# Query and key stack expansion: full-height selector matmuls over an overlapped selector table

A Trainium2 kernel in raw Bass, reviewed for correctness before it was run.

## The reference

~~~python
import numpy as np
import jax
import jax.numpy as jnp
def _softmax(x, axis=-1):
    return jax.nn.softmax(x, axis=axis)
def _gelu(x):
    return jax.nn.gelu(x, approximate=True)
def _silu(x):
    return jax.nn.silu(x)
def _sigmoid(x):
    return jax.nn.sigmoid(x)
def _layernorm(x, axis=-1, eps=1e-05):
    m = jnp.mean(x, axis=axis, keepdims=True)
    v = jnp.var(x, axis=axis, keepdims=True)
    return (x - m) / jnp.sqrt(v + eps)
def _scatter_add(tgt, idx, src, axis=0):
    return tgt.at[idx].add(src)
def _segment_sum(src, seg, n):
    return jax.ops.segment_sum(src, seg, n)
kernel_name = 'mk_decoder_postln_d1_seqx_r4_f511cb'
def setup_inputs(seed: int=0):
    np.random.seed(seed)
    _w = jnp.asarray
    def _rec_inputs():
        import jax
        import jax.numpy as jnp
        _rk = jax.random.key(seed)
        x = -0.0002928 + 1 * jax.random.normal(jax.random.fold_in(_rk, 1), (16, 256, 256), jnp.float32)
        _lenS = 256 - jax.random.randint(jax.random.fold_in(_rk, 7), (16,), 0, max(1, 256 // 4) + 1, jnp.int32)
        _lenS2 = 256 - jax.random.randint(jax.random.fold_in(_rk, 8), (16,), 0, max(1, 256 // 4) + 1, jnp.int32)
        _ctx_1024P = jax.random.normal(jax.random.fold_in(_rk, 11), (16, 16, 256), jnp.float32)
        _ctx_1024c = jax.random.dirichlet(jax.random.fold_in(_rk, 511), 0.3 * jnp.ones((16,), jnp.float32), (16, 256))
        _ctx_1024t = jnp.einsum('bsk,bkd->bsd', _ctx_1024c, _ctx_1024P)
        _ctx_1024t = _ctx_1024t * jax.lax.rsqrt(jnp.mean(jnp.square(_ctx_1024t)) + 1e-12) * 0.953939
        ctx_1024 = -1.39393e-06 + 0.999914 * (_ctx_1024t + 0.3 * jax.random.normal(jax.random.fold_in(_rk, 611), (16, 256, 256), jnp.float32))
        return (x, ctx_1024)
    x, ctx_1024 = _rec_inputs()
    def _L0_attn_setup():
        import jax, jax.numpy as jnp
        import numpy as np
        N_HEADS = 16
        D_MODEL = 256
        SEQ_LEN = 512
        BATCH = 4
        key = jax.random.key(seed)
        k1, k2, k3 = jax.random.split(key, 3)
        std = 1.0 / np.sqrt(D_MODEL)
        x = jax.random.normal(k1, (BATCH, SEQ_LEN, D_MODEL), dtype=jnp.float32)
        w_qkv = std * jax.random.normal(k2, (D_MODEL, 3 * D_MODEL), dtype=jnp.float32)
        w_o = std * jax.random.normal(k3, (D_MODEL, D_MODEL), dtype=jnp.float32)
        return {'x': x, 'w_qkv': w_qkv, 'w_o': w_o}
    _L0_attn_all = _L0_attn_setup()
    _L0_attn_in = {k: v for k, v in _L0_attn_all.items() if k in ('w_qkv', 'w_o')}
    del _L0_attn_all
    def _L0_xattn_setup():
        import jax, jax.numpy as jnp
        import numpy as np
        DIM = 256
        NUM_HEADS = 16
        HEAD_DIM = DIM // NUM_HEADS
        key = jax.random.key(seed)
        ks = jax.random.split(key, 11)
        B, N, C = (2, 512, DIM)
        s = 1.0 / np.sqrt(C)
        inp = {'q': jax.random.normal(ks[0], (B, N, C), jnp.float32), 'k': jax.random.normal(ks[1], (B, N, C), jnp.float32), 'v': jax.random.normal(ks[2], (B, N, C), jnp.float32), 'Wq': jax.random.normal(ks[3], (C, C), jnp.float32) * s, 'bq': jnp.zeros((C,), jnp.float32), 'Wk': jax.random.normal(ks[4], (C, C), jnp.float32) * s, 'bk': jnp.zeros((C,), jnp.float32), 'Wv': jax.random.normal(ks[5], (C, C), jnp.float32) * s, 'bv': jnp.zeros((C,), jnp.float32), 'Wo': jax.random.normal(ks[6], (C, C), jnp.float32) * s, 'bo': jnp.zeros((C,), jnp.float32)}
        return inp
    _L0_xattn_all = _L0_xattn_setup()
    _L0_xattn_in = {k: v for k, v in _L0_xattn_all.items() if k in ('Wq', 'bq', 'Wk', 'bk', 'Wv', 'bv', 'Wo', 'bo')}
    del _L0_xattn_all
    def _L0_ffn_setup():
        import jax, jax.numpy as jnp
        import numpy as np
        DIM = 256
        HIDDEN = 768
        SCALE = 1.0 / 127.0
        def _dequant(w_int, dtype):
            return w_int.astype(dtype) * jnp.asarray(SCALE, dtype)
        key = jax.random.key(seed)
        k_x, k_g, k_u, k_d = jax.random.split(key, 4)
        x = jax.random.normal(k_x, (4, 512, DIM), dtype=jnp.float32)
        w_gate = jax.random.randint(k_g, (HIDDEN, DIM), -127, 128, dtype=jnp.int32)
        w_up = jax.random.randint(k_u, (HIDDEN, DIM), -127, 128, dtype=jnp.int32)
        w_down = jax.random.randint(k_d, (DIM, HIDDEN), -127, 128, dtype=jnp.int32)
        return {'x': x, 'w_gate': w_gate, 'w_up': w_up, 'w_down': w_down}
    _L0_ffn_all = _L0_ffn_setup()
    _L0_ffn_in = {k: v for k, v in _L0_ffn_all.items() if k in ('w_gate', 'w_up', 'w_down')}
    del _L0_ffn_all
    return {'x': x, 'ctx_1024': ctx_1024, 'L0_attn_w_qkv': _L0_attn_in['w_qkv'], 'L0_attn_w_o': _L0_attn_in['w_o'], 'L0_xattn_Wq': _L0_xattn_in['Wq'], 'L0_xattn_bq': _L0_xattn_in['bq'], 'L0_xattn_Wk': _L0_xattn_in['Wk'], 'L0_xattn_bk': _L0_xattn_in['bk'], 'L0_xattn_Wv': _L0_xattn_in['Wv'], 'L0_xattn_bv': _L0_xattn_in['bv'], 'L0_xattn_Wo': _L0_xattn_in['Wo'], 'L0_xattn_bo': _L0_xattn_in['bo'], 'L0_ffn_w_gate': _L0_ffn_in['w_gate'], 'L0_ffn_w_up': _L0_ffn_in['w_up'], 'L0_ffn_w_down': _L0_ffn_in['w_down']}
def reference(x, ctx_1024, L0_attn_w_qkv, L0_attn_w_o, L0_xattn_Wq, L0_xattn_bq, L0_xattn_Wk, L0_xattn_bk, L0_xattn_Wv, L0_xattn_bv, L0_xattn_Wo, L0_xattn_bo, L0_ffn_w_gate, L0_ffn_w_up, L0_ffn_w_down):
    import jax
    import jax.numpy as jnp
    def _L0_attn_ref(x, w_qkv, w_o):
        import jax, jax.numpy as jnp
        import numpy as np
        N_HEADS = 16
        D_MODEL = 256
        SEQ_LEN = 512
        BATCH = 4
        *lead, seq_len, d_model = x.shape
        head_dim = d_model // N_HEADS
        qkv = x @ w_qkv
        qkv = qkv.reshape(*qkv.shape[:-1], N_HEADS, 3 * head_dim)
        qkv = jnp.einsum('...Thd->...hTd', qkv)
        q, k, v = jnp.split(qkv, 3, axis=-1)
        scores = jnp.einsum('...hqd,...hkd->...hqk', q, k) / np.sqrt(d_model).astype(x.dtype)
        causal = jnp.tri(seq_len, dtype=bool)
        scores = jnp.where(causal, scores, jnp.asarray(-1e+30, dtype=scores.dtype))
        attn = jax.nn.softmax(scores, axis=-1)
        out = jnp.einsum('...hqk,...hkd->...qhd', attn, v)
        out = out.reshape(*out.shape[:-2], d_model)
        return out @ w_o
    def _L0_xattn_ref(q, k, v, Wq, bq, Wk, bk, Wv, bv, Wo, bo):
        import jax, jax.numpy as jnp
        import numpy as np
        DIM = 256
        NUM_HEADS = 16
        HEAD_DIM = DIM // NUM_HEADS
        B, Nq, C = q.shape
        Nkv = k.shape[1]
        H, D = (NUM_HEADS, HEAD_DIM)
        qh = (q @ Wq.T + bq).reshape(B, Nq, H, D).transpose(0, 2, 1, 3)
        kh = (k @ Wk.T + bk).reshape(B, Nkv, H, D).transpose(0, 2, 1, 3)
        vh = (v @ Wv.T + bv).reshape(B, Nkv, H, D).transpose(0, 2, 1, 3)
        scale = D ** (-0.5)
        attn = jax.nn.softmax(jnp.einsum('bhqd,bhkd->bhqk', qh, kh) * scale, axis=-1)
        out = jnp.einsum('bhqk,bhkd->bhqd', attn, vh)
        out = out.transpose(0, 2, 1, 3).reshape(B, Nq, C)
        return out @ Wo.T + bo
    def _L0_ffn_ref(x, w_gate, w_up, w_down):
        import jax, jax.numpy as jnp
        import numpy as np
        DIM = 256
        HIDDEN = 768
        SCALE = 1.0 / 127.0
        def _dequant(w_int, dtype):
            return w_int.astype(dtype) * jnp.asarray(SCALE, dtype)
        wg = _dequant(w_gate, x.dtype)
        wu = _dequant(w_up, x.dtype)
        wd = _dequant(w_down, x.dtype)
        gate = jnp.einsum('bsd,hd->bsh', x, wg)
        up = jnp.einsum('bsd,hd->bsh', x, wu)
        h = jax.nn.silu(gate) * up
        return jnp.einsum('bsh,dh->bsd', h, wd)
    x = _layernorm(x + _L0_attn_ref(x, L0_attn_w_qkv, L0_attn_w_o), axis=-1)
    x = _layernorm(x + _L0_xattn_ref(x, ctx_1024, ctx_1024, L0_xattn_Wq, L0_xattn_bq, L0_xattn_Wk, L0_xattn_bk, L0_xattn_Wv, L0_xattn_bv, L0_xattn_Wo, L0_xattn_bo), axis=-1)
    x = _layernorm(x + _L0_ffn_ref(x, L0_ffn_w_gate, L0_ffn_w_up, L0_ffn_w_down), axis=-1)
    return x
_drawn_inputs = setup_inputs
def setup_inputs(seed=0):
    import zlib
    import numpy as np
    out = dict(_drawn_inputs(seed))
    spreads = {'L0_xattn_bq': (0.0, 0.277),
     'L0_xattn_bk': (0.0, 0.8),
     'L0_xattn_bv': (0.0, 0.1),
     'L0_xattn_bo': (0.0, 0.1)}
    factors = {}
    for name, (base, spread) in spreads.items():
        noise = np.random.default_rng([zlib.crc32(name.encode()), seed]).standard_normal(out[name].shape)
        drawn = base * np.exp(spread * noise) if base else spread * noise
        out[name] = jnp.asarray(drawn.astype(out[name].dtype))
    for name, factor in factors.items():
        out[name] = (out[name] * factor).astype(out[name].dtype)
    return out
~~~

## The kernel before

This version passed the check below.

Parts that the change does not touch are left out, as marked.

~~~python
from contextlib import ExitStack
import concourse.bass as bass
from concourse import mybir
P = 128
SEQS, SEQ, D = 16, 256, 256
HEADS, HD = 16, 16
HIDDEN = 768
GROUP = 2
TOK = GROUP * SEQ
TT = TOK // P
GROUPS = SEQS // GROUP
DK = D // P
HK = HIDDEN // P
PAIRS = HEADS // 2
SLOT = P // 2
MAX_ROW = 3 * HD
VW = 32
EPS = 1e-5
MASKED = -1e30
QSCALE = 1.0 / 127.0
SELF_SCALE = 1.0 / 16.0
CROSS_SCALE = 1.0 / 4.0
WEIGHTS = ["sq", "sk", "sv", "so", "cq", "ck", "cv", "co"]
PROBS = 6
SCORE_LEAD = 22
WEIGH_LAG = 2
STAGES = {"c0": 0, "c1": 1, "s0": 2, "s1": 3}
X_SIDE = ([("transpose", "x", 0), ("transpose", "x", 1), ("project", "sq", 0), ("project", "sq", 1), ("value", "sv", 0)]
          + [("stack", "sq", t) for t in range(PAIRS)]
          + [("project", "sk", 0), ("project", "sk", 1), ("value", "sv", 1)]
          + [("stack", "sk", t) for t in range(PAIRS)])
X1_SIDE = ([("transpose", "x1", 0), ("transpose", "x1", 1), ("project", "cq", 0), ("project", "cq", 1)]
           + [("stack", "cq", t) for t in range(PAIRS)])
CTX_SIDE = [("transpose", "ctx", 0), ("transpose", "ctx", 1), ("project", "ck", 0), ("project", "ck", 1),
            ("value", "cv", 0), ("value", "cv", 1)]
CTX_STACKS = [("stack", "ck", t) for t in range(PAIRS)]
FFN = [("transpose", "x2", 0), ("transpose", "x2", 1)]
for _k in range(HK):
    FFN += [("gate", "", _k), ("up", "", _k)] + ([("split", "", _k - 1)] if _k else [])
FFN += [("split", "", HK - 1)]
DOWN = [("down", "", 0), ("down", "", 1), ("norm", "y0", 0), ("norm", "y1", 0)]
FREE = ("split", "norm")
def attention_steps(stages, early, late):
# ... lines 44 to 47 left out
    for n in range(total + SCORE_LEAD + WEIGH_LAG + 8):
# ... lines 49 to 74 left out
        elif late and late_from is not None and n >= late_from:
            steps.append(late.pop(0))
            while late and late[0][0] in FREE:
                steps.append(late.pop(0))
    return steps + late
PROLOGUE = X_SIDE + attention_steps(["s0", "s1"], [], CTX_SIDE + CTX_STACKS)
BODY = X1_SIDE + attention_steps(["c0", "c1", "s0", "s1"], X_SIDE, FFN + DOWN + CTX_SIDE + CTX_STACKS)
EPILOGUE = X1_SIDE + attention_steps(["c0", "c1"], [], FFN + DOWN)
def drained_by(step):
    kind, what, n = step
    if kind == "stack":
        return "act" if what[0] == "s" or n % 2 == 0 else "dve"
    return "act" if (kind, what) == ("value", "sv") else "dve"
def signals(step):
# ... lines 89 to 93 left out
    if kind in ("transpose", "project", "turn", "gate"):
        out["high"] = 1
    if kind == "scores":
        out["scores"] = out["row_max"] = 1
    if kind == "maxima":
        out["max_sent"] = 32
        out["neg_max"] = 2 if what[0] == "s" else 0
    if kind == "exps":
        out["logits"] = out["exps"] = 1
        out["masked"] = 1 if what[0] == "s" else 0
    if kind == "weigh" and n % 2 == 1:
        out["summed"] = out["unweighed"] = 1
# ... lines 106 to 117 left out
    if (kind, n) == ("transpose", 0) and what in ("x", "ctx"):
        out["loaded_" + what] = 16
    return out
NAMES = sorted({name for table in (BODY, EPILOGUE) for step in table for name in signals(step)})
class Tally:
# ... lines 123 to 132 left out
    def now(self, name):
        return self.start[name] + self.local[name]
    def passed(self, step):
        for name, n in signals(step).items():
            self.local[name] += n
            self.marks[step, name] = self.now(name)
    def after(self, step, name):
        return self.marks.get((step, name), self.start[name])
    def slot(self, name):
        return self.local[name] % 2
def wait_for(eng, sem, value):
    if not (isinstance(value, int) and value <= 0):
        eng.wait_ge(sem, value)
def decoder_layer(nc, x, ctx_in, weights, w_gate_up, w_down, bias_qk, bias_vo, selectors, ident_in, mask_in, out):
    f32, f32r, bf16, i32 = mybir.dt.float32, mybir.dt.float32r, mybir.dt.bfloat16, mybir.dt.int32
    ALU, ACT, AX = mybir.AluOpType, mybir.ActivationFunctionType, mybir.AxisListType.X
    stack = ExitStack()
    with stack:
        def sb(name, shape, dt=f32):
            return stack.enter_context(nc.sbuf_tensor(name, shape, dt))
        w_hi = sb("w_hi", [P, len(WEIGHTS), DK, D], f32r)
        w_lo = sb("w_lo", [P, len(WEIGHTS), DK, D], f32r)
        gate_up = sb("gate_up", [P, 2, DK, HIDDEN], f32r)
        down_w = sb("down_w", [P, HK, D], f32r)
        select = sb("select", [P, 4, P], f32r)
        ident = sb("ident", [P, P])
        ident_bf = sb("ident_bf", [P, P], bf16)
        causal = sb("causal", [P, P], bf16)
        b_qk = sb("b_qk", [P, 5])
        b_vo = sb("b_vo", [P, 2, D])
        half = sb("half", [P, 2])
        x_in = sb("x_in", [P, TT, D])
        ctx = sb("ctx", [P, TT, D])
        r1 = sb("r1", [P, TT, D])
        x1 = sb("x1", [P, TT, D])
        r2 = sb("r2", [P, TT, D])
        t_hi = sb("t_hi", [P, DK, TOK], f32r)
        t_lo = sb("t_lo", [P, DK, TOK], f32r)
        p_hi = sb("p_hi", [P, DK, TOK], f32r)
        p_lo = sb("p_lo", [P, DK, TOK], f32r)
        stacks = {w: sb("stack_" + w, [P, PAIRS, TOK], f32r) for w in ("sq", "sk", "cq", "ck")}
        h_hi, h_lo = stacks["cq"], stacks["ck"]
        values = {w: sb("values_" + w, [P, TT, HEADS, VW]) for w in ("sv", "cv")}
        row_max = sb("row_max", [P, 2, 3, HEADS])
        neg_max = sb("neg_max", [P, 2, 2, HEADS])
        max_t = sb("max_t", [HEADS, SEQ], f32r)
# ... lines 179 to 191 left out
        general = stack.enter_context(nc.psum_tensor("general", [P, 2, 512], f32))
        score = stack.enter_context(nc.psum_tensor("score", [P, 2, 512], f32))
        logit = stack.enter_context(nc.psum_tensor("logit", [P, 2, 512], f32))
        summed = stack.enter_context(nc.psum_tensor("summed", [P, 2, 512], f32))
        sem = {name: stack.enter_context(nc.semaphore(name)) for name in NAMES}
        consts_in = stack.enter_context(nc.semaphore("consts_in"))
        staged = [stack.enter_context(nc.semaphore(f"staged{n}")) for n in range(6)]
        unstaged = stack.enter_context(nc.semaphore("unstaged"))
        prepared = stack.enter_context(nc.semaphore("prepared"))
        waited = stack.enter_context(nc.semaphore("waited"))
        lot_hi = stack.enter_context(nc.semaphore("lot_hi"))
        block = stack.enter_context(nc.Block())
        def group_rows(dram, g):
            return dram.rearrange("(g t p) d -> g p t d", t=TT, p=P)[g]
        def feature_bias(what, j):
            return {"cq": b_qk[:, j:j + 1], "ck": b_qk[:, 2 + j:3 + j]}.get(what, 0.0)
        def head_index(h):
            return (h % 2) * PAIRS + h // 2
        def apart(eng):
            eng.sem_inc(waited, 1)
        def tables(eng, tally, walk):
            walk(PROLOGUE, 0, None)
            with eng.Fori(0, GROUPS - 1) as i:
                tally.enter(i)
                walk(BODY, i + 1, i)
            tally.enter(GROUPS - 1)
            walk(EPILOGUE, None, GROUPS - 1)
        stage = [values["sv"][:].rearrange("p a b c -> p (a b c)"), values["cv"][:].rearrange("p a b c -> p (a b c)")]
        LOTS = [(weights[:, 0:2048], 2048, f32), (weights[:, 2048:4096], 2048, f32), (w_gate_up[:, 0:1536], 1536, i32),
                (w_gate_up[:, 1536:3072], 1536, i32), (w_down, 1536, i32), (selectors, 4 * P, f32)]
        @block.sync
        def _(sp):
            for dst, src in ((ident, ident_in), (probs[:, 0, 0:P], mask_in), (b_qk, bias_qk), (b_vo, bias_vo)):
                sp.dma_start(dst[:], src).then_inc(consts_in, 16)
            for n, (src, cols, dt) in enumerate(LOTS):
                if n >= 2:
                    sp.wait_ge(unstaged, n - 1)
                sp.dma_start(stage[n % 2][:, 0:cols].bitcast(dt), src).then_inc(staged[n], 16)
            tally = Tally()
            sp.sem_inc(sem["stored"], 1)
            sp.dma_start(x_in[:], group_rows(x, 0)).then_inc(sem["loaded_x"], 16)
            sp.dma_start(ctx[:], group_rows(ctx_in, 0)).then_inc(sem["loaded_ctx"], 16)
            def walk(steps, front, back):
                for step in steps:
                    kind, what, n = step
                    if (kind, what, n) == ("transpose", "x", 1):
                        sp.wait_ge(sem["made"], tally.now("made") + 1)
                        apart(sp)
                        sp.wait_ge(sem["residual_x"], tally.now("residual_x"))
                        apart(sp)
                        sp.dma_start(x_in[:], group_rows(x, (front + 1) % GROUPS)).then_inc(sem["loaded_x"], 16)
# ... lines 243 to 246 left out
                    if kind == "maxima":
# ... lines 248 to 250 left out
                        for s in range(2):
                            row = s * SLOT + MAX_ROW
                            sp.dma_start(q[row:row + 1, :, b * SEQ:(b + 1) * SEQ].bitcast(f32),
                                         max_t[s * PAIRS:(s + 1) * PAIRS, :].bitcast(f32)).then_inc(sem["max_sent"], 16)
# ... lines 255 to 263 left out
            sp.wait_ge(sem["stored"], tally.now("stored") + 1)
        @block.tensor
        def _(pe):
            pe.wait_ge(consts_in, 64)
            pe.wait_ge(prepared, 1)
            tally = Tally()
            def split_matmuls(dst, lhs, rhs):
                terms = [(l, r, k) for k in range(DK) for l, r in ((lhs[0], rhs[0]), (lhs[1], rhs[0]), (lhs[0], rhs[1]))]
                for n, (l, r, k) in enumerate(terms):
                    last = nc.tensor.matmul(dst, l(k), r(k), start=(n == 0), stop=(n == len(terms) - 1))
                return last
            def walk(steps, front, back):
                drains = []
                for step in steps:
# ... lines 278 to 287 left out
                    if kind == "transpose":
                        src = {"x": x_in, "x1": x1, "ctx": ctx, "x2": r2}[what]
                        if what in ("x", "ctx"):
                            name = "loaded_" + what
                            pe.wait_ge(sem[name], tally.now(name) + (16 if n == 0 else 0))
                        else:
                            pe.wait_ge(sem[what], tally.now(what))
                        for tt in range(TT):
                            last = nc.tensor.transpose(bank[:, tt * P:(tt + 1) * P], src[:, tt, n * P:(n + 1) * P], ident[:])
                        last.then_inc(sem["made"], 1)
                    if kind in ("project", "value"):
                        src = {"sq": "x", "sk": "x", "sv": "x", "cq": "x1", "ck": "ctx", "cv": "ctx"}[what]
                        pe.wait_ge(sem["drained_dve"], tally.after(("transpose", src, 1), "drained_dve"))
                        w = WEIGHTS.index(what)
                        if kind == "project":
                            cols = slice(n * P, (n + 1) * P)
                            last = split_matmuls(bank,
                                                 [lambda k, w_=w_: w_[:, w, k, cols] for w_ in (w_hi, w_lo)],
                                                 [lambda k, t_=t_: t_[:, k, :] for t_ in (t_hi, t_lo)])
                        else:
                            for m in range(2):
                                tok = slice((2 * n + m) * P, (2 * n + m + 1) * P)
                                last = split_matmuls(bank[:, m * D:(m + 1) * D],
                                                     [lambda k, t_=t_: t_[:, k, tok] for t_ in (t_hi, t_lo)],
                                                     [lambda k, w_=w_: w_[:, w, k, :] for w_ in (w_hi, w_lo)])
                        last.then_inc(sem["made"], 1)
                    if kind == "stack":
                        j = n // 4
                        pe.wait_ge(sem["drained_dve"], tally.after(("project", what, j), "drained_dve"))
                        which = 0 if what[1] == "q" else 2
                        pair = slice(32 * (n % 4), 32 * (n % 4 + 1))
                        nc.tensor.matmul(bank, select[pair, which, :], p_hi[pair, j, :], start=True, stop=False)
                        nc.tensor.matmul(bank, select[pair, which + 1, :], p_lo[pair, j, :],
                                         start=False, stop=True).then_inc(sem["made"], 1)
                    if kind == "scores":
                        b, rows, t = int(what[1]), slice((n % 2) * SLOT, (n % 2 + 1) * SLOT), n // 2
                        q, k = stacks[what[0] + "q"], stacks[what[0] + "k"]
                        base = b * SEQ
                        if n < 2 * PAIRS:
                            for w in ("q", "k"):
                                made = ("stack", what[0] + w, t)
                                by = "drained_" + drained_by(made)
                                pe.wait_ge(sem[by], tally.after(made, by))
                        wait_for(pe, sem["row_max"], tally.now("row_max") - 1)
                        bank = score[:, tally.slot("scores"), :]
                        if what[0] == "c":
                            for qt in range(2):
                                last = nc.tensor.matmul(bank[:, qt * SEQ:(qt + 1) * SEQ], q[rows, t, base + qt * P:base + (qt + 1) * P],
                                                        k[rows, t, base:base + SEQ], start=True, stop=True)
                        else:
                            nc.tensor.matmul(bank[:, 0:P], q[rows, t, base:base + P], k[rows, t, base:base + P],
                                             start=True, stop=False, skip_group_check=True)
                            nc.tensor.matmul(bank[:, P:3 * P], q[rows, t, base + P:base + 2 * P], k[rows, t, base:base + SEQ],
                                             start=False, stop=False, skip_group_check=True)
                            diagonal = bank[:, 0:4 * P].rearrange("p (a b c) -> p a b c", a=2, b=2)[:, :, 0, :]
                            last = nc.tensor.matmul(diagonal, ident_bf[:], causal[:].unsqueeze(1).broadcast_to([P, 2, P]),
                                                    start=False, stop=True, skip_group_check=True)
                        last.then_inc(sem["scores"], 1)
                    if kind == "maxima":
                        if what[0] == "s":
                            pe.wait_ge(sem["neg_max"], tally.now("neg_max") + 2)
                        else:
                            pe.wait_ge(sem["row_max"], tally.after(("scores", what, HEADS - 1), "row_max"))
                        for qt in range(2):
                            last = nc.tensor.transpose(bank[0:HEADS, qt * P:(qt + 1) * P], neg_max[:, STAGES[what] % 2, qt, :], ident[:])
                        last.then_inc(sem["made"], 1)
                    if kind == "exps":
                        b, rows, t = int(what[1]), slice((n % 2) * SLOT, (n % 2 + 1) * SLOT), n // 2
                        q, k = stacks[what[0] + "q"], stacks[what[0] + "k"]
                        base = b * SEQ
# ... lines 358 to 360 left out
                        bank = logit[:, tally.slot("logits"), :]
                        nc.tensor.matmul(bank[:, 0:SEQ], k[rows, t, base:base + P], q[rows, t, base:base + SEQ], start=True, stop=True)
                        if what[0] == "c":
                            last = nc.tensor.matmul(bank[:, SEQ:2 * SEQ], k[rows, t, base + P:base + 2 * P], q[rows, t, base:base + SEQ],
                                                    start=True, stop=True)
                        else:
                            last = nc.tensor.matmul(bank[:, SEQ:SEQ + P], k[rows, t, base + P:base + 2 * P],
                                                    q[rows, t, base + P:base + 2 * P], start=True, stop=True)
                        last.then_inc(sem["logits"], 1)
                    if kind == "weigh":
                        b, v = int(what[1]), values[what[0] + "v"]
                        if n == 0:
                            for part in range(2):
                                made = ("value", what[0] + "v", part)
                                by = "drained_" + drained_by(made)
                                pe.wait_ge(sem[by], tally.after(made, by))
                        ready = "masked" if what[0] == "s" else "exps"
                        pe.wait_ge(sem[ready], tally.after(("exps", what, 4 * n + 3), ready))
                        if n % 2 == 0:
                            wait_for(pe, sem["unweighed"], tally.now("unweighed") - 1)
                        for kt in range(2):
                            first_q = P if (kt == 1 and what[0] == "s") else 0
                            for c in range(4):
                                width = SEQ - first_q
                                last = nc.tensor.matmul(summed[c * 32:(c + 1) * 32, n // 2, (n % 2) * SEQ + first_q:(n % 2 + 1) * SEQ],
                                                        v[:, 2 * b + kt, 4 * n + c, :],
                                                        probs[:, probs_slot[what, 4 * n + c], kt * SEQ:kt * SEQ + width],
                                                        start=(kt == 0), stop=(kt == 1), skip_group_check=True)
                        if n % 2 == 1:
                            last.then_inc(sem["summed"], 1)
# ... lines 391 to 433 left out
        def _(act):
# ... lines 435 to 437 left out
            def walk(steps, front, back):
                for step in steps:
                    kind, what, n = step
                    bank = general[:, tally.slot("made"), :]
                    if kind in ("transpose", "project", "turn"):
                        act.wait_ge(sem["made"], tally.now("made") + 1)
                        if kind == "turn":
                            nc.scalar.activation(o_hi[:].rearrange("p k t -> p (k t)"), bank, ACT.Identity).then_inc(sem["high"], 1)
                        elif kind == "transpose":
                            nc.scalar.activation(t_hi[:, n, :], bank, ACT.Identity).then_inc(sem["high"], 1)
                        else:
                            nc.scalar.activation(p_hi[:, n, :], bank, ACT.Identity,
                                                 bias=feature_bias(what, n)).then_inc(sem["high"], 1)
                    if kind == "stack" and drained_by(step) == "act":
                        act.wait_ge(sem["made"], tally.now("made") + 1)
                        nc.scalar.activation(stacks[what][:, n, :], bank, ACT.Identity,
                                             bias=b_qk[:, 4:5] if what[1] == "k" else 0.0).then_inc(sem["drained_act"], 1)
                    if (kind, what) == ("value", "sv"):
                        act.wait_ge(sem["made"], tally.now("made") + 1)
                        nc.scalar.copy(values["sv"][:, 2 * n:2 * n + 2, :, 0:HD],
                                       bank.rearrange("p (t h d) -> p t h d", t=2, h=HEADS)).then_inc(sem["drained_act"], 1)
                    if kind == "exps":
                        width = 2 * SEQ if what[0] == "c" else SEQ + P
                        act.wait_ge(sem["logits"], tally.now("logits") + 1)
                        nc.scalar.activation(probs[:, tally.local["exps"] % PROBS, 0:width], logit[:, tally.slot("logits"), 0:width], ACT.Exp,
                                             scale=CROSS_SCALE if what[0] == "c" else SELF_SCALE).then_inc(sem["exps"], 1)
                    if kind == "weigh" and n % 2 == 1:
                        act.wait_ge(sem["summed"], tally.now("summed") + 1)
                        nc.scalar.copy(o_un[:, n - 1:n + 1, :],
                                       summed[:, n // 2, :].rearrange("p (g q) -> p g q", g=2)).then_inc(sem["unweighed"], 1)
                    if kind == "gate":
                        act.wait_ge(sem["made"], tally.now("made") + 1)
                        nc.scalar.activation(tanh[:, n % 2, :], bank, ACT.Tanh, scale=0.5 * QSCALE).then_inc(sem["high"], 1)
                    if kind == "split":
                        act.wait_ge(sem["drained_dve"], tally.after(("up", "", n), "drained_dve"))
                        nc.scalar.copy(h_hi[:, n, :], hidden[:, n % 2, :]).then_inc(sem["hidden_high"], 1)
                    tally.passed(step)
            tables(act, tally, walk)
        @block.vector
        def _(dve):
            dve.wait_ge(consts_in, 64)
            nc.vector.tensor_copy(ident_bf[:], ident[:])
            nc.vector.tensor_copy(causal[:], probs[:, 0, 0:P])
            nc.vector.memset(half[:], -0.5)
            w_hi2, w_lo2 = (w[:].rearrange("p a b c -> p (a b c)") for w in (w_hi, w_lo))
            gate_up2 = gate_up[:].rearrange("p a b c -> p (a b c)")
            for n, (_, cols, dt) in enumerate(LOTS):
                dve.wait_ge(staged[n], 16)
                src = stage[n % 2][:, 0:cols].bitcast(dt)
                if n < 2:
                    part = slice(n * cols, (n + 1) * cols)
                    nc.vector.tensor_copy(w_hi2[:, part], src).then_inc(lot_hi, 1)
                    dve.wait_ge(lot_hi, n + 1)
                    nc.vector.tensor_tensor(w_lo2[:, part], src, w_hi2[:, part].bitcast(f32), ALU.subtract).then_inc(unstaged, 1)
                else:
                    dst = [gate_up2[:, 0:1536], gate_up2[:, 1536:3072], down_w[:].rearrange("p k d -> p (k d)"),
                           select[:].rearrange("p a b -> p (a b)")][n - 2]
                    nc.vector.tensor_copy(dst, src).then_inc(unstaged, 1)
            dve.wait_ge(unstaged, len(LOTS))
            for n, w in enumerate(("sv", "cv")):
                nc.vector.memset(values[w][:, :, :, HD + 1:VW], 0.0)
                last = nc.vector.memset(values[w][:, :, :, HD:HD + 1], 1.0)
            last.then_inc(prepared, 1)
            tally = Tally()
            def own(ins):
                own_done[0] += 1
                ins.then_inc(sem["dve_own"], 1)
                dve.wait_ge(sem["dve_own"], tally.now("dve_own") + own_done[0])
            own_done = [0]
            def normalise_stats(rows, which, first):
                for m in range(2):
                    last = nc.vector.bn_stats(bn[:, m, :], rows[:, first + m, :])
                    if m == 1:
                        own(last)
                        apart(dve)
                for m in range(2):
                    last = nc.vector.bn_aggr(norms[which][:, first + m, :], bn[:, m, :])
                    last.then_inc(sem["stats"], 1)
            def walk(steps, front, back):
                for step in steps:
# ... lines 518 to 523 left out
                    if kind in ("transpose", "project", "turn"):
                        dve.wait_ge(sem["high"], tally.now("high") + 1)
                        if kind == "turn":
                            nc.vector.tensor_tensor(o_lo[:].rearrange("p k t -> p (k t)"), bank,
                                                    o_hi[:].rearrange("p k t -> p (k t)").bitcast(f32), ALU.subtract).then_inc(sem["drained_dve"], 1)
                        elif kind == "transpose":
                            nc.vector.tensor_tensor(t_lo[:, n, :], bank, t_hi[:, n, :].bitcast(f32), ALU.subtract).then_inc(sem["drained_dve"], 1)
                        else:
                            nc.vector.scalar_tensor_tensor(out=p_lo[:, n, :], in0=bank, scalar=feature_bias(what, n),
                                                           in1=p_hi[:, n, :].bitcast(f32), op0=ALU.add,
                                                           op1=ALU.subtract).then_inc(sem["drained_dve"], 1)
                    if kind == "stack" and mine:
                        if what[1] == "k":
                            ins = nc.vector.tensor_scalar(stacks[what][:, n, :], bank, b_qk[:, 4:5], None, ALU.add)
                        else:
                            ins = nc.vector.tensor_copy(stacks[what][:, n, :], bank)
                        ins.then_inc(sem["drained_dve"], 1)
                    if (kind, what) == ("value", "cv"):
                        nc.vector.tensor_tensor(values["cv"][:, 2 * n:2 * n + 2, :, 0:HD],
                                                bank.rearrange("p (t h d) -> p t h d", t=2, h=HEADS),
                                                b_vo[:, 0, :].rearrange("p (h d) -> p h d", h=HEADS).unsqueeze(1).broadcast_to([P, 2, HEADS, HD]),
                                                ALU.add).then_inc(sem["drained_dve"], 1)
                    if kind == "scores":
                        dve.wait_ge(sem["scores"], tally.now("scores") + 1)
                        bank, at, par = score[:, tally.slot("scores"), :], head_index(n), STAGES[what] % 2
                        if what[0] == "c":
                            nc.vector.tensor_reduce(neg_max[:, par, :, at], bank.rearrange("p (t k) -> p t k", t=2), AX, ALU.max,
                                                    negate=True).then_inc(sem["row_max"], 1)
                        else:
                            nc.vector.tensor_reduce(row_max[:, par, :, at], bank[:, 0:3 * P].rearrange("p (t k) -> p t k", t=3), AX,
                                                    ALU.max, negate=True).then_inc(sem["row_max"], 1)
                    if kind == "maxima":
                        par = STAGES[what] % 2
# ... lines 557 to 564 left out
                    if kind == "normalise":
                        heads = bank.rearrange("p (h c) -> p h c", c=VW)
                        own(nc.vector.reciprocal(inv[:, n, :], heads[:, :, HD]))
                        nc.vector.tensor_tensor(o_tok[:, n, :].rearrange("p (h d) -> p h d", d=HD), heads[:, :, 0:HD],
                                                inv[:, n, :].unsqueeze(2).broadcast_to([P, HEADS, HD]), ALU.mult).then_inc(sem["drained_dve"], 1)
                    if kind == "output":
                        b, which = int(what[1]), "x1" if what[0] == "s" else "x2"
# ... lines 572 to 579 left out
                    if kind == "gate":
                        if n >= 1:
                            dve.wait_ge(sem["drained_dve"], tally.after(("up", "", n - 1), "drained_dve"))
                        dve.wait_ge(sem["high"], tally.now("high") + 1)
                        nc.vector.scalar_tensor_tensor(out=gated[:], in0=tanh[:, n % 2, :], scalar=1.0, in1=bank,
                                                       op0=ALU.add, op1=ALU.mult).then_inc(sem["drained_dve"], 1)
# ... lines 586 to 596 left out
                    if kind == "norm":
                        dst, rows, which = {"s": (x1, r1, "x1"), "c": (r2, r2, "x2"), "y": (r2, r2, "y")}[what[0]]
                        made = ("down", "", int(what[1])) if what[0] == "y" else ("output", what, 0)
                        dve.wait_ge(sem["rstd"], tally.after(made, "rstd"))
                        for t in range(2 * int(what[1]), 2 * int(what[1]) + 2):
                            nc.vector.tensor_scalar(dst[:, t, :], rows[:, t, :], norms[which][:, t, 0:1], rstds[which][:, t:t + 1],
                                                    ALU.subtract, ALU.mult).then_inc(sem[which], 1)
                    tally.passed(step)
            tables(dve, tally, walk)
        @block.gpsimd
        def _(pool):
# ... lines 608 to 614 left out
            own_done = [0]
            def inverse_deviation(which, first):
                pool.wait_ge(sem["stats"], tally.now("stats") + 2)
                apart(pool)
                v, two = ve[which], slice(first, first + 2)
                own(nc.gpsimd.tensor_scalar(v[:, two], norms[which][:, two, 1], EPS, None, ALU.add))
                nc.gpsimd.tensor_tensor(rstds[which][:, two], v[:, two], half[:], ALU.pow).then_inc(sem["rstd"], 1)
            def walk(steps, front, back):
                for step in steps:
# ... lines 624 to 634 left out
                        nc.gpsimd.tensor_tensor(r2[:], x1[:], b_vo[:, 1, :].unsqueeze(1).broadcast_to([P, TT, D]),
                                                ALU.add).then_inc(sem["residual_x1"], 1)
                    if kind == "exps" and what[0] == "s":
                        pool.wait_ge(sem["exps"], tally.now("exps") + 1)
                        apart(pool)
                        blocks = probs[:, tally.local["exps"] % PROBS, :].rearrange("p (a b) -> p a b", a=2)[:, :, 0:P]
                        nc.gpsimd.affine_select(out=blocks, in_=blocks, compare_op=ALU.is_ge, fill=0.0, base=0,
                                                pattern=[[0, 2], [1, P]], channel_multiplier=-1).then_inc(sem["masked"], 1)
                    if kind == "output":
                        inverse_deviation("x1" if what[0] == "s" else "x2", 2 * int(what[1]))
                    if kind == "down":
                        inverse_deviation("y", 2 * n)
                    if kind == "split":
                        pool.wait_ge(sem["hidden_high"], tally.now("hidden_high") + 1)
                        apart(pool)
                        nc.gpsimd.tensor_tensor(h_lo[:, n, :], hidden[:, n % 2, :], h_hi[:, n, :].bitcast(f32),
                                                ALU.subtract).then_inc(sem["hidden"], 1)
                    tally.passed(step)
            tables(pool, tally, walk)
def _constants():
    import numpy as np
    places = {0: (0, 2), 1: (1,), 2: (0, 1), 3: (2,)}
    sel = np.zeros((P, 4, P), np.float32)
    for which, blocks in places.items():
        for head in range(P // HD):
            for d in range(HD):
                for blk in blocks:
                    sel[head * HD + d, which, head % 2 * SLOT + blk * HD + d] = 1.0
    row = np.arange(P)
    mask = np.where(row[None, :] > row[:, None], MASKED, 0.0).astype(np.float32)
    one_row = (row % SLOT == MAX_ROW).astype(np.float32)[:, None]
    return sel.reshape(P, -1), np.eye(P, dtype=np.float32), mask, one_row
def kernel(**inputs):
    import numpy as np
    import concourse.bacc as _bacc
    from concourse import mybir as _mybir
    from concourse.bass_utils import run_bass_kernel_spmd as _run
    a = {name: np.asarray(v) for name, v in inputs.items()}
    def rows(w):
        return w.reshape(-1, P, w.shape[1]).transpose(1, 0, 2)
    qkv = a["L0_attn_w_qkv"].reshape(D, HEADS, 3, HD).transpose(2, 0, 1, 3).reshape(3, D, D)
    mats = [qkv[0], qkv[1], qkv[2], a["L0_attn_w_o"]] + [a["L0_xattn_W" + n].T for n in "qkvo"]
    weights = np.stack([rows(m) for m in mats], 1).reshape(P, -1)
    gate_up = np.stack([rows(a["L0_ffn_w_gate"].T), rows(a["L0_ffn_w_up"].T)], 1).reshape(P, -1)
    down = rows(a["L0_ffn_w_down"].T).reshape(P, -1)
    sel, eye, mask, one_row = _constants()
    bias_qk = np.concatenate([a["L0_xattn_bq"].reshape(2, P).T, a["L0_xattn_bk"].reshape(2, P).T, one_row], 1)
    bias_vo = np.broadcast_to(np.stack([a["L0_xattn_bv"], a["L0_xattn_bo"]])[None], (P, 2, D))
    laid = {"x": a["x"].reshape(SEQS * SEQ, D), "ctx": a["ctx_1024"].reshape(SEQS * SEQ, D), "weights": weights,
            "gate_up": gate_up, "down": down, "bias_qk": bias_qk, "bias_vo": bias_vo, "selectors": sel, "ident": eye, "mask": mask}
    nc = _bacc.Bacc("TRN2", target_bir_lowering=False, num_devices=1)
    nc.disable_value_cache = True
    arrays, args = {}, []
    for name, value in laid.items():
        value = np.ascontiguousarray(value)
        arrays[name + "_dram"] = value
        args.append(nc.dram_tensor(name + "_dram", value.shape, _mybir.dt.from_np(value.dtype), kind="ExternalInput").ap())
    y = nc.dram_tensor("y_dram", (SEQS * SEQ, D), _mybir.dt.float32, kind="ExternalOutput").ap()
    decoder_layer(nc, *args, y)
    r = _run(nc, [arrays], core_ids=[0])
    return r.results[0]["y_dram"].reshape(SEQS, SEQ, D)
~~~

## The change

Each stack step spreads a pair of heads from `p_hi` and `p_lo` into 64-row slots, so that one score matmul sums the hi·hi, hi·lo and lo·hi products. The new version contracts over all 128 partitions instead of a 32-row strip, with a separate 128-column selector window for each pair. To keep the table small, the block order becomes q = [hi, hi, lo] and k = [lo, hi, hi], so that the q and k windows read the same ones at shifted starts. The table takes 1072 columns, and its staging lot, SBUF tensor and host constant change to match.

~~~diff
--- before.py
+++ after.py
@@ -14,8 +14,10 @@
 PAIRS = HEADS // 2
 SLOT = P // 2
 MAX_ROW = 3 * HD
 VW = 32
+SELECT_AT = {("q", "hi"): HD, ("k", "hi"): 0, ("q", "lo"): 4 * P + HD, ("k", "lo"): 4 * P + 3 * HD}
+SELECTS = 8 * P + 3 * HD
 EPS = 1e-5
 MASKED = -1e30
 QSCALE = 1.0 / 127.0
 SELF_SCALE = 1.0 / 16.0
@@ -153,9 +155,9 @@
         w_hi = sb("w_hi", [P, len(WEIGHTS), DK, D], f32r)
         w_lo = sb("w_lo", [P, len(WEIGHTS), DK, D], f32r)
         gate_up = sb("gate_up", [P, 2, DK, HIDDEN], f32r)
         down_w = sb("down_w", [P, HK, D], f32r)
-        select = sb("select", [P, 4, P], f32r)
+        select = sb("select", [P, SELECTS], f32r)
         ident = sb("ident", [P, P])
         ident_bf = sb("ident_bf", [P, P], bf16)
         causal = sb("causal", [P, P], bf16)
         b_qk = sb("b_qk", [P, 5])
@@ -217,9 +219,9 @@
             tally.enter(GROUPS - 1)
             walk(EPILOGUE, None, GROUPS - 1)
         stage = [values["sv"][:].rearrange("p a b c -> p (a b c)"), values["cv"][:].rearrange("p a b c -> p (a b c)")]
         LOTS = [(weights[:, 0:2048], 2048, f32), (weights[:, 2048:4096], 2048, f32), (w_gate_up[:, 0:1536], 1536, i32),
-                (w_gate_up[:, 1536:3072], 1536, i32), (w_down, 1536, i32), (selectors, 4 * P, f32)]
+                (w_gate_up[:, 1536:3072], 1536, i32), (w_down, 1536, i32), (selectors, SELECTS, f32)]
         @block.sync
         def _(sp):
             for dst, src in ((ident, ident_in), (probs[:, 0, 0:P], mask_in), (b_qk, bias_qk), (b_vo, bias_vo)):
                 sp.dma_start(dst[:], src).then_inc(consts_in, 16)
@@ -313,12 +315,11 @@
                         last.then_inc(sem["made"], 1)
                     if kind == "stack":
                         j = n // 4
                         pe.wait_ge(sem["drained_dve"], tally.after(("project", what, j), "drained_dve"))
-                        which = 0 if what[1] == "q" else 2
-                        pair = slice(32 * (n % 4), 32 * (n % 4 + 1))
-                        nc.tensor.matmul(bank, select[pair, which, :], p_hi[pair, j, :], start=True, stop=False)
-                        nc.tensor.matmul(bank, select[pair, which + 1, :], p_lo[pair, j, :],
+                        high, low = (SELECT_AT[what[1], part] + P * (n % 4) for part in ("hi", "lo"))
+                        nc.tensor.matmul(bank, select[:, high:high + P], p_hi[:, j, :], start=True, stop=False)
+                        nc.tensor.matmul(bank, select[:, low:low + P], p_lo[:, j, :],
                                          start=False, stop=True).then_inc(sem["made"], 1)
                     if kind == "scores":
                         b, rows, t = int(what[1]), slice((n % 2) * SLOT, (n % 2 + 1) * SLOT), n // 2
                         q, k = stacks[what[0] + "q"], stacks[what[0] + "k"]
@@ -490,9 +491,9 @@
                     dve.wait_ge(lot_hi, n + 1)
                     nc.vector.tensor_tensor(w_lo2[:, part], src, w_hi2[:, part].bitcast(f32), ALU.subtract).then_inc(unstaged, 1)
                 else:
                     dst = [gate_up2[:, 0:1536], gate_up2[:, 1536:3072], down_w[:].rearrange("p k d -> p (k d)"),
-                           select[:].rearrange("p a b -> p (a b)")][n - 2]
+                           select[:]][n - 2]
                     nc.vector.tensor_copy(dst, src).then_inc(unstaged, 1)
             dve.wait_ge(unstaged, len(LOTS))
             for n, w in enumerate(("sv", "cv")):
                 nc.vector.memset(values[w][:, :, :, HD + 1:VW], 0.0)
@@ -652,19 +653,19 @@
                     tally.passed(step)
             tables(pool, tally, walk)
 def _constants():
     import numpy as np
-    places = {0: (0, 2), 1: (1,), 2: (0, 1), 3: (2,)}
-    sel = np.zeros((P, 4, P), np.float32)
+    places = {("q", "hi"): (0, 1), ("q", "lo"): (2,), ("k", "hi"): (1, 2), ("k", "lo"): (0,)}
+    sel = np.zeros((P, SELECTS), np.float32)
     for which, blocks in places.items():
         for head in range(P // HD):
             for d in range(HD):
                 for blk in blocks:
-                    sel[head * HD + d, which, head % 2 * SLOT + blk * HD + d] = 1.0
+                    sel[head * HD + d, SELECT_AT[which] + head // 2 * P + head % 2 * SLOT + blk * HD + d] = 1.0
     row = np.arange(P)
     mask = np.where(row[None, :] > row[:, None], MASKED, 0.0).astype(np.float32)
     one_row = (row % SLOT == MAX_ROW).astype(np.float32)[:, None]
-    return sel.reshape(P, -1), np.eye(P, dtype=np.float32), mask, one_row
+    return sel, np.eye(P, dtype=np.float32), mask, one_row
 def kernel(**inputs):
     import numpy as np
     import concourse.bacc as _bacc
     from concourse import mybir as _mybir
~~~

## The check

The check is the build for the chip, then a run in the instruction-level simulator with its race detector on. The run must end, and the outputs must be finite and agree with the reference within bounds. The ways it can end:

A. it passes
B. a data race: two accesses to the same memory (SBUF, PSUM or DRAM) that nothing orders, a PSUM bank conflict among them
C. a semaphore race: a wait that different increments can meet, or an increment or clear that is not ordered with a wait and can change what the wait sees
D. deadlock or hang: instructions wait on each other for ever, whether the build finds the cycle, the simulator stops, or the run times out
E. NaN or inf turns up in an output or on the way
F. wrong values: finite, but they differ from the reference by more than the check allows
G. a read of memory that was never written or still holds another tile's data, or an access out of bounds
H. the build refuses the kernel: no space, an operand or instruction that the hardware rules do not allow, or a check of the builder such as low-precision accumulation
I. the chip stops the program with an error

## The review, before the run

**Selector contents.** This is the riskiest part, because windows now overlap.
- `SELECT_AT` gives q-hi 16, k-hi 0, q-lo 528, k-lo 560.
- q-hi writes blocks 0 and 1 from 16; k-hi writes blocks 1 and 2 from 0. Both put ones at 128·pair + 64·parity + 16..47, with identical rows and `d`.
- q-lo writes block 2 from 528 and k-lo block 0 from 560. Both land at 560 + 128·pair + 64·parity + 0..15.

**Strays inside a window.**
- q-hi for pair m covers 16+128m to 143+128m. Its last 16 columns are block 0 of the next pair, which is empty.
- For m=3 the q-hi window ends at 527, and the lo ones start at 560.
- q-lo ends at 655+128m and k-lo at 687+128m; the next pair's first one is at 688+128m.
- The last k-lo window is 944..1071, exactly `SELECTS` = 1072. No slice leaves the tensor.

**Block 3.** It must stay zero in q, and in k hold only `one_row`.
- q-hi offsets 48..63 and 112..127 map to absolute 64..79 and 128..143 (plus 128m), all zero.
- k-hi 48..63 and 112..127, q-lo 576..591 and 640..655, and k-lo 608..623 and 672..687 are zero too.
- So `MAX_ROW` = 48 stays free for the DMA of `max_t`, and the 1 from `b_qk[:, 4:5]` is undisturbed.

**Product.** q = [hi, hi, lo] against k = [lo, hi, hi] gives hi·lo + hi·hi + lo·hi, the same three terms as before. No other code shown depends on the block order.

**Contraction over 128 rows.** Row `head * HD + d` with `head // 2` equal to `n % 4` is the old 32-row strip. Rows of other pairs hold zeros in the window. `p_hi[:, n, :]` and `p_lo[:, n, :]` are written on all 128 partitions, so zero meets finite written data and adds nothing.

**Ordering of p_hi and p_lo.**
- Read after write: PE waits `tally.after(("project", what, j), "drained_dve")`. DVE waited on `high` first, so ACT's write is covered.
- Write after read: ACT rewrites `p_hi` only after a later project's `made`. PE increments `made` in order after the stack matmuls.
- The wider read is still one instruction under the same waits. Increments per stack step are unchanged: one `made`, then one drain.

**PSUM.** It is the same `general` bank, with `start=True` then `stop=True` over the whole 128×512 output. Accumulation is unchanged.

**Staging.**
- Lot 5 uses `stage[1]`, `values["cv"]`, which has 4·16·32 = 2048 columns; 1072 fit.
- The DMA waits `unstaged` ≥ 4, so lot 3 is out of that stage. DVE waits `staged[5]`, and PE waits `prepared`, which follows all six lots.
- The later memsets and value drains overwrite the leftovers, as before.
- DRAM shape (128, 1072), the lot width and `select[:]` agree. `sel` no longer needs the reshape.

**Builder rules.** `select` is still written as f32r by `tensor_copy`. Window starts are multiples of 16 elements, so they are aligned. Ones and zeros are exact.

**SBUF space.** This place deserves the least trust, because lines 179 to 191 are not shown.
- `select` grows from 2048 to 4288 bytes per partition.
- The shown tensors come to about 179,036 bytes.
- Inferring the hidden ones from use: probs 12288, o_un 4096, o_hi and o_lo 4096, o_tok 2048, inv 128, tanh 4096, gated 2048, hidden 4096, statistics about 240. The total is about 212,172.
- The Trainium skill's SBUF page gives roughly 208 KiB usable, about 212,800 bytes. That leaves about 650 bytes before padding of the small tensors, which costs a little over a hundred. It appears to fit, narrowly. Separate windows for all four roles would need 8192 bytes and would not fit, which matches the overlapped design.

Chances: A 0.90, B 0.01, C 0.01, D 0.01, E 0.01, F 0.02, G 0.01, H 0.03, I 0.00

Forecast: A

## The result

The version passed the check.

## Which parts matter

Each of these was run through the same check:

- the change without its part at lines 157 to 157 (from `select = sb("select", [P, 4, P], f32r)`) of the kernel before: was refused by the build ("IndexError: slice (Some(16), Some(144), None) for dimension 1 is out of range [0, 4] for [128, 4, 128] /   line 267, in decoder_layer: @block.tensor /   line 433, in _: tables(pe, tally, walk)")
- the change without its part at lines 221 to 320 (from `(w_gate_up[:, 1536:3072], 1536, i32), (w_down, 1536, i32), (selectors,`) of the kernel before: was refused by the build ("AssertionError: in_.size() = 137216, out.size() = 65536 in_.shape = (128, 1072), out.shape = (128, 512) /   line 695, in kernel: decoder_layer(nc, *args, y) /   line 224, in decoder_layer: @block.sync")

## Why

The pass rests on the layout of the shared selector table, on who writes the operands that are now read at full height, and on all sizes moving together.

**Overlapped windows.**
- q-hi and k-hi share one set of ones: blocks (0, 1) from column 16 and blocks (1, 2) from column 0 both land at 128·pair + 64·parity + 16..47, on the same rows.
- q-lo (block 2 from 528) and k-lo (block 0 from 560) both land at 560 + 128·pair + 64·parity + 0..15.
- No window picks up a neighbour's ones. The q-hi window of pair m ends at 143+128m, and the next pair's ones start at 144+128m. The k-lo window ends at 687+128m, and the next ones start at 688+128m.

**Block order.** The new order is q = [hi, hi, lo] and k = [lo, hi, hi]. Their products are hi·lo, hi·hi and lo·hi, the three terms of the old order. The old order, with q's hi blocks at 0 and 2 and k's at 0 and 1, could not share one set of hi ones, because the two spacings differ.

With the old `places` under the new starts, q-hi would put ones at columns 48..63. The k-hi window would read these as block 3. That would add a head value to `MAX_ROW`, where k must hold only the 1 from `b_qk[:, 4:5]`, and the score would be wrong (not run).

**Block 3.** It is zero in all four kinds of window, so q row 48 is zero when the scores are taken. It stays free for the later DMA from `max_t`.

**Full-height operands.** `select[:, high:high + P]` multiplies the other pairs' rows by zero. This is harmless only if those rows hold finite values, because zero times NaN is NaN. ACT writes `p_hi[:, n, :]` and DVE writes `p_lo[:, n, :]`, each on all 128 partitions. An unwritten row would have made the matmul a read of memory that was never written (not run).

**Ordering.**
- Before reading, PE waits on `tally.after(("project", what, j), "drained_dve")`. DVE had itself waited for ACT's `high`.
- ACT overwrites `p_hi` only after a later project's `made`, which PE signals after the earlier stack matmuls.
- Each stack step still makes one `made` increment.

**Sizes.** The last k-lo window is 944..1071, and `SELECTS` is 1072. A table of 8·P columns would leave that slice out of range (not run). Lot 5 lands in `stage[1]`, which has 2048 columns, after `unstaged` reaches 4, so lot 3 has been read.

**Leave-out runs.**
- With the old `select` allocation, the build stops on slice 16..144 against dimension 1 of size 4. That is the q-hi window for `n % 4` = 0.
- Without the part at lines 221 to 320, the staging DMA fails because the source has 137216 elements (128·1072) and the destination 65536 (128·512).
- The first run shows that the allocation must hold the windows the matmuls slice, and the second that the host table and the staging lot must agree. Both stop at the build, so neither tests the numbers.

**Not settled.** No run left out the new `places` or isolated the new matmul lines. The build accepted the larger `select`, but no run printed how much SBUF is left. Whether separate windows (8192 bytes) would have fitted was not run.

## On a chip

The simulator pass leaves open whether the chip's f32r matmul carries `p_hi` and `p_lo` unchanged through the ones and zeros of `select`; nothing shown measures that. It also leaves open any gain or loss in time: the Trainium skill's TensorE page says that a K=32 matmul takes as long as a K=128 one, and that gains at small K come from tiles running at once.

## The review in hindsight

The forecast was right. The step that decided it was working out each window in columns: "Both put ones at 128·pair + 64·parity + 16..47, with identical rows and `d`", followed by the stray check at the windows' upper edges and the check that block 3 stays empty. The line "`p_hi[:, n, :]` and `p_lo[:, n, :]` are written on all 128 partitions" closed the risk that the wider contraction reads rows never written.

The SBUF paragraph has a real flaw. The total for the shown tensors is right, but the rest is inferred from use. Even so, "Separate windows for all four roles would need 8192 bytes and would not fit" is stated as a fact. The pass confirms that 4288 bytes fit and says nothing about 8192.

## What to carry to other kernels

When several operands read overlapping windows of one constant table, write out the columns of the ones for each role and check both edges of every window, the last one against the table's width. When a contraction is widened and zeros are relied on to mask the extra rows, check that those rows of the other operand are always written, and with finite values, before the read. When a constant's shape changes, follow it through the host array, the DMA width, the staging buffer and the on-chip tensor; in the runs above, leaving the old allocation or the old staging width in place was refused by the build.
